# A change to a kernel

A Trainium2 kernel in Tile. Each change is traced through the code before it is run; then its result is given, and at the end why.

## The reference

~~~python
import numpy as np
import jax
import jax.numpy as jnp
def _softmax(x, axis=-1):
    return jax.nn.softmax(x, axis=axis)
def _gelu(x):
    return jax.nn.gelu(x, approximate=True)
def _silu(x):
    return jax.nn.silu(x)
def _sigmoid(x):
    return jax.nn.sigmoid(x)
def _layernorm(x, axis=-1, eps=1e-05):
    m = jnp.mean(x, axis=axis, keepdims=True)
    v = jnp.var(x, axis=axis, keepdims=True)
    return (x - m) / jnp.sqrt(v + eps)
def _scatter_add(tgt, idx, src, axis=0):
    return tgt.at[idx].add(src)
def _segment_sum(src, seg, n):
    return jax.ops.segment_sum(src, seg, n)
kernel_name = 'mk_recurrent_d1_jaxref_r4_6f8e87'
def setup_inputs(seed: int=0):
    np.random.seed(seed)
    _w = jnp.asarray
    def _L0_attn_setup():
        import jax, jax.numpy as jnp
        import numpy as np
        B, N, H = (1, 1024, 512)
        NH, HD = (16, H // 16)
        WINDOW = 1024
        EPS = 1e-06
        THETA = 10000.0
        NEG = -1e+30
        def rmsnorm(x, w):
            var = jnp.mean(jnp.square(x.astype(jnp.float32)), axis=-1, keepdims=True)
            return (x * jax.lax.rsqrt(var + EPS)).astype(w.dtype) * w
        def rotate_half(x):
            x1, x2 = (x[..., :x.shape[-1] // 2], x[..., x.shape[-1] // 2:])
            return jnp.concatenate((-x2, x1), axis=-1)
        key = jax.random.key(seed)
        k1, k2, k3 = jax.random.split(key, 3)
        x = jax.random.normal(k1, (B, N, H), dtype=jnp.float32)
        w_qkv = jax.random.normal(k2, (H, 3 * H), dtype=jnp.float32) * (1.0 / np.sqrt(H))
        w_out = jax.random.normal(k3, (H, H), dtype=jnp.float32) * (1.0 / np.sqrt(H))
        q_gamma = jnp.ones((HD,), dtype=jnp.float32)
        k_gamma = jnp.ones((HD,), dtype=jnp.float32)
        return {'x': x, 'w_qkv': w_qkv, 'w_out': w_out, 'q_gamma': q_gamma, 'k_gamma': k_gamma}
    _L0_attn_in = _L0_attn_setup()
    def _L0_ffn_setup():
        import jax, jax.numpy as jnp
        import numpy as np
        DIM = 512
        HID = 1408
        ZERO_POINT = 128.0
        def _qlinear(x, wq, scale):
            W = (wq.astype(jnp.float32) - ZERO_POINT) * scale[:, None]
            return jnp.einsum('bsd,hd->bsh', x, W)
        key = jax.random.key(seed)
        ks = jax.random.split(key, 7)
        B, S = (4, 512)
        sg = jax.random.uniform(ks[1], (HID,)) * (0.02 / np.sqrt(DIM)) + 0.0001
        su = jax.random.uniform(ks[3], (HID,)) * (0.02 / np.sqrt(DIM)) + 0.0001
        sd = jax.random.uniform(ks[5], (DIM,)) * (0.02 / np.sqrt(HID)) + 0.0001
        return {'x': jax.random.normal(ks[0], (B, S, DIM), dtype=jnp.float32), 'wq_gate': jax.random.randint(ks[2], (HID, DIM), 0, 64, dtype=jnp.int32), 's_gate': sg, 'wq_up': jax.random.randint(ks[4], (HID, DIM), 0, 64, dtype=jnp.int32), 's_up': su, 'wq_down': jax.random.randint(ks[6], (DIM, HID), 0, 64, dtype=jnp.int32), 's_down': sd}
    _L0_ffn_in = _L0_ffn_setup()
    _d = {'L0_attn_x': _L0_attn_in['x'], 'L0_attn_w_qkv': _L0_attn_in['w_qkv'], 'L0_attn_w_out': _L0_attn_in['w_out'], 'L0_attn_q_gamma': _L0_attn_in['q_gamma'], 'L0_attn_k_gamma': _L0_attn_in['k_gamma'], 'L0_ffn_wq_gate': _L0_ffn_in['wq_gate'], 'L0_ffn_s_gate': _L0_ffn_in['s_gate'], 'L0_ffn_wq_up': _L0_ffn_in['wq_up'], 'L0_ffn_s_up': _L0_ffn_in['s_up'], 'L0_ffn_wq_down': _L0_ffn_in['wq_down'], 'L0_ffn_s_down': _L0_ffn_in['s_down']}
    _x0 = _d['L0_attn_x']
    _d['L0_attn_x'] = jax.random.normal(jax.random.fold_in(jax.random.key(seed), 1), (4, 512, 512), dtype=_x0.dtype)
    del _x0
    return _d
def reference(L0_attn_x, L0_attn_w_qkv, L0_attn_w_out, L0_attn_q_gamma, L0_attn_k_gamma, L0_ffn_wq_gate, L0_ffn_s_gate, L0_ffn_wq_up, L0_ffn_s_up, L0_ffn_wq_down, L0_ffn_s_down):
    def _L0_attn_ref(x, w_qkv, w_out, q_gamma, k_gamma):
        import jax, jax.numpy as jnp
        import numpy as np
        B, N, H = (1, 1024, 512)
        NH, HD = (16, H // 16)
        WINDOW = 1024
        EPS = 1e-06
        THETA = 10000.0
        NEG = -1e+30
        def rmsnorm(x, w):
            var = jnp.mean(jnp.square(x.astype(jnp.float32)), axis=-1, keepdims=True)
            return (x * jax.lax.rsqrt(var + EPS)).astype(w.dtype) * w
        def rotate_half(x):
            x1, x2 = (x[..., :x.shape[-1] // 2], x[..., x.shape[-1] // 2:])
            return jnp.concatenate((-x2, x1), axis=-1)
        b, n, _ = x.shape
        qkv = jnp.einsum('bnh,hm->bnm', x, w_qkv)
        q, k, v = jnp.split(qkv, 3, axis=-1)
        q = q.reshape(b, n, NH, HD).transpose(0, 2, 1, 3)
        k = k.reshape(b, n, NH, HD).transpose(0, 2, 1, 3)
        v = v.reshape(b, n, NH, HD).transpose(0, 2, 1, 3)
        q = rmsnorm(q, q_gamma)
        k = rmsnorm(k, k_gamma)
        inv_freq = 1.0 / THETA ** (jnp.arange(0, HD, 2, dtype=jnp.float32) / HD)
        t = jnp.arange(n, dtype=jnp.float32)
        freqs = t[:, None] * inv_freq[None, :]
        emb = jnp.concatenate((freqs, freqs), axis=-1)
        cos = jnp.cos(emb)[None, None, :, :]
        sin = jnp.sin(emb)[None, None, :, :]
        q = q * cos + rotate_half(q) * sin
        k = k * cos + rotate_half(k) * sin
        kv_len = k.shape[-2]
        q_idx = jnp.arange(n)[:, None] + (kv_len - n)
        k_idx = jnp.arange(kv_len)[None, :]
        mask = (q_idx >= k_idx) & (q_idx - k_idx <= WINDOW)
        scores = jnp.einsum('bhqd,bhkd->bhqk', q, k) / np.sqrt(HD)
        scores = jnp.where(mask[None, None, :, :], scores, NEG)
        attn = jax.nn.softmax(scores, axis=-1)
        out = jnp.einsum('bhqk,bhkd->bhqd', attn, v)
        out = out.transpose(0, 2, 1, 3).reshape(b, n, H)
        return jnp.einsum('bnh,hm->bnm', out, w_out)
    def _L0_ffn_ref(x, wq_gate, s_gate, wq_up, s_up, wq_down, s_down):
        import jax, jax.numpy as jnp
        import numpy as np
        DIM = 512
        HID = 1408
        ZERO_POINT = 128.0
        def _qlinear(x, wq, scale):
            W = (wq.astype(jnp.float32) - ZERO_POINT) * scale[:, None]
            return jnp.einsum('bsd,hd->bsh', x, W)
        gate = _qlinear(x, wq_gate, s_gate)
        gate = jax.nn.silu(gate)
        up = _qlinear(x, wq_up, s_up)
        return _qlinear(gate * up, wq_down, s_down)
    x = L0_attn_x
    xn = _layernorm(x, axis=-1)
    s = _L0_attn_ref(xn, L0_attn_w_qkv, L0_attn_w_out, L0_attn_q_gamma, L0_attn_k_gamma)
    g = _silu(_L0_ffn_ref(xn, L0_ffn_wq_gate, L0_ffn_s_gate, L0_ffn_wq_up, L0_ffn_s_up, L0_ffn_wq_down, L0_ffn_s_down))
    x = x + s * g
    return x
_drawn_inputs = setup_inputs
def setup_inputs(seed=0):
    import zlib
    import numpy as np
    out = dict(_drawn_inputs(seed))
    spreads = {'L0_attn_q_gamma': (1.0, 0.6), 'L0_attn_k_gamma': (1.0, 0.6)}
    factors = {'L0_attn_w_qkv': 8.0,
     'L0_attn_w_out': 8.0,
     'L0_ffn_s_gate': 8.0,
     'L0_ffn_s_up': 8.0,
     'L0_ffn_s_down': 8.0}
    for name, (base, spread) in spreads.items():
        noise = np.random.default_rng([zlib.crc32(name.encode()), seed]).standard_normal(out[name].shape)
        drawn = base * np.exp(spread * noise) if base else spread * noise
        out[name] = jnp.asarray(drawn.astype(out[name].dtype))
    for name, factor in factors.items():
        out[name] = (out[name] * factor).astype(out[name].dtype)
    return out
~~~

## The kernel

This version passes the check below. Parts that the changes do not touch are left out, as marked.

~~~python
from contextlib import ExitStack
import numpy as np
import concourse.bass as bass
import concourse.tile as tile
from concourse import mybir
from concourse.bass import ts
from concourse.masks import make_identity
from concourse._compat import with_exitstack
F32 = mybir.dt.float32
F32R = mybir.dt.float32r
BF16 = mybir.dt.bfloat16
U32 = mybir.dt.uint32
# ... lines 13 to 18 left out
B, N, D = 4, 512, 512
NH, HD = 16, 32
HID = 1408
NT = N // P
# ... lines 23 to 58 left out
):
# ... lines 60 to 78 left out
    def bank_a(name):
        return ps_a.tile([P, 512], F32, tag="a", name=name)
    def bank_t(name):
        return ps_t.tile([P, 512], F32, tag="t", name=name)
# ... lines 83 to 151 left out
    def prepare_scales(srow, at):
        tp = bank_t("sps")
# ... lines 154 to 157 left out
            nc.vector.tensor_copy(gam[:, :, 1, lo : lo + half], gam[:, :, 0, hi : hi + half])
        tab_f = tab.rearrange("p t a c d -> p t (a c d)")
        gam_f = gam.rearrange("p a c d -> p (a c d)")
        nc.vector.tensor_tensor(
            tab_f, tab_f, gam_f.unsqueeze(1).to_broadcast([P, NT, 4 * HD]), ALU.mult
        )
    def preparations():
        down = 0
        for fs in chunks:
            for f in fs:
                for name, src, dst in (("g", wq_gate, wgT), ("u", wq_up, wuT)):
                    yield src[ts(f, P), :], NC, dst[:, :, ts(f, P)], f"{name}_{f}"
            while down <= fs[-1]:
                n = min(4, NF - down)
                for m in range(NC):
                    yield (
                        wq_down[ts(m, P), down * P : (down + n) * P],
                        n,
                        wdT[:, down : down + n, ts(m, P)],
                        f"d_{m}_{down}",
                    )
                down += n
    todo = list(preparations())
    n_prep = len(todo)
    largest = const.tile([P, n_prep], F32, name="largest")
    loaded, cast, finished = [], [], set()
    rooms = [piece(i) for i in range(NC)]
    rooms += [wout[:, i, :] for i in range(NC)] + [oT[:, g, :] for g in range(1, NC)]
    now = [0]
    def load_weights(n):
        for _ in range(n):
            if todo and rooms:
                src, k, dst, name = todo.pop(0)
                room = rooms.pop(0)
                raw = room[:, : k * P]
                nc.sync.dma_start(raw.bitcast(U32), src.bitcast(U32))
                loaded.append((now[0], room, raw, k, dst, name))
    def cast_weights():
        _, room, raw, k, dst, name = loaded.pop(0)
# ... lines 197 to 204 stand in the diff
                nc.tensor.transpose(bank[:, ts(i * 4 + c, P)], narrow[:, ts(c, P)], ident16)
        for i, (_, room, _, k, dst, name) in enumerate(blocks):
            at = len(finished)
            nc.vector.tensor_scalar(
                dst,
                bank[:, i * 4 * P : (i * 4 + k) * P].rearrange("p (c r) -> p c r", r=P),
                -ZERO_POINT,
                None,
                ALU.add,
                ALU.max,
                accum_out=largest[:, at : at + 1],
            )
# ... lines 217 to 227 stand in the diff
                cast_weights()
    def find_wide():
        assert len(finished) == n_prep
        row = small.tile([P, 1], F32, tag="row", name="largest_row")
        nc.vector.tensor_reduce(row, largest, AX.X, ALU.max)
        yield
        tp = bank_t("largest_t")
        nc.tensor.transpose(tp[0:1, 0:P], row, ident)
        nc.vector.tensor_reduce(row[0:1, :], tp[0:1, 0:P], AX.X, ALU.max)
        nc.vector.tensor_single_scalar(wide, row[0:1, :], EXACT_MAX, ALU.is_ge)
        yield
    units = [(b, g) for b in range(B) for g in range(NC)]
    qT = seq.tile([P, N], F32, name="qT")
    kT = seq.tile([P, N], F32, name="kT")
    xnT = seq.tile([P, NC, N], F32, name="xnT")
    xh = seq.tile([P, NC, N], F32R, name="xh")
    xl = seq.tile([P, NC, N], F32R, name="xl")
    acc = seq.tile([P, NT, D], F32, name="acc")
    h = seq.tile([P, FC, 2, N], F32R, name="h")
    minus_half = const.tile([P, 2 * HPG], F32, name="minus_half")
    nc.gpsimd.memset(minus_half, -0.5)
    def inverse_root(dst, a, eps):
        nc.gpsimd.tensor_scalar_add(dst, a, eps)
        nc.gpsimd.tensor_tensor(dst, dst, minus_half[:, : dst.shape[-1]], ALU.pow)
    class Norm:
        def __init__(self, b):
            self.b = b
            self.mv = small.tile([P, NT, 2], F32, tag="mv", name=f"mv_{b}")
            self.rstd = small.tile([P, NT], F32, tag="ln_rstd", name=f"ln_rstd_{b}")
        def stats(self, t):
            st = small.tile([P, nc.vector.BN_STATS_DIM], F32, tag="st", name=f"st_{self.b}_{t}")
            nc.vector.bn_stats(st, x_tiles[self.b, t])
            nc.vector.bn_aggr(self.mv[:, t, :], st)
        def roots(self, ts_):
            inverse_root(self.rstd[:, ts_], self.mv[:, ts_, 1], LN_EPS)
        def apply(self, t):
            xt = x_tiles[self.b, t]
            nc.vector.tensor_scalar(
                xt, xt, self.mv[:, t, 0:1], self.rstd[:, t : t + 1], ALU.subtract, ALU.mult
            )
        def turn(self, t):
            tp = bank_t(f"xnt_{self.b}_{t}")
            for c in range(NC):
                nc.tensor.transpose(tp[:, ts(c, P)], x_tiles[self.b, t][:, ts(c, P)], ident)
            nc.scalar.copy(xnT[:, :, ts(t, P)], tp.rearrange("p (c r) -> p c r", r=P))
        def cut(self, t, engine=nc.gpsimd):
            cols = ts(t, P)
            nc.scalar.copy(xh[:, :, cols], xnT[:, :, cols])
            engine.tensor_tensor(
                xl[:, :, cols], xnT[:, :, cols], xh[:, :, cols].bitcast(F32), ALU.subtract
            )
    squares = seq.tile([P, 2 * P], F32, name="squares")
    class Projection:
# ... lines 281 to 284 left out
        def product(self, t, other=False):
            bank = (bank_t if other else bank_a)(f"qkv_{self.b}_{self.g}_{t}")[:, : 3 * P]
            for c in range(NC):
                nc.tensor.matmul(
                    bank.rearrange("p (i d) -> p i d", i=3),
                    lhsT=xnT[:, c, ts(t, P)],
                    rhs=wqkv[:, c, :, self.g, :],
                    start=(c == 0),
                    stop=(c == NC - 1),
                )
            self.banks[t] = bank
        def square(self, t):
            nc.scalar.activation(squares, self.banks[t][:, : 2 * P], AF.Square)
        def keep(self, t):
            nc.scalar.copy(self.v[:, t, :], self.banks[t][:, 2 * P :])
        def rotate(self, t, squared=False, adder=nc.gpsimd):
            bank = self.banks[t]
            name = f"{self.b}_{self.g}_{t}"
            if not squared:
                self.square(t)
                self.keep(t)
            qk = qp.tile([P, 2 * P], F32, tag="qk", name=f"qk_{name}")
            qs = tp_.tile([P, 2 * P], F32, tag="qs", name=f"qs_{name}")
            def four(a):
                return a.rearrange("p (i h d) -> p i h d", i=2, d=HD)
            def table(k, cols):
                a = tab[:, t, :, k, cols]
                return a.unsqueeze(2).to_broadcast([P, 2, HPG, a.shape[-1]])
            bank4 = four(bank[:, : 2 * P])
            nc.vector.tensor_tensor(four(qk), bank4, table(0, slice(0, HD)), ALU.mult)
            for lo, hi in ((0, half), (half, 0)):
                lo, hi = slice(lo, lo + half), slice(hi, hi + half)
                nc.vector.tensor_tensor(
                    four(qs)[:, :, :, lo], bank4[:, :, :, hi], table(1, lo), ALU.mult
                )
            ss = small.tile([P, 2 * HPG], F32, tag="ss", name=f"ss_{name}")
            nc.vector.tensor_reduce(ss, heads(squares), AX.X, ALU.add)
            adder.tensor_tensor(qk, qk, qs, ALU.add)
            inverse_root(ss, ss, HD * RMS_EPS)
            nc.gpsimd.tensor_tensor(
                heads(qk), heads(qk), ss.unsqueeze(2).to_broadcast([P, 2 * HPG, HD]), ALU.mult
            )
            self.qk[t] = qk
        def turn(self):
            for i, dst in enumerate((qT, kT)):
                tp = bank_t(f"qkt{i}_{self.b}_{self.g}")
                for t in range(NT):
# ... lines 332 to 338 stand in the diff
            self.keys = (t + 1) * P
            self.id = f"{b}_{g}_{t}"
            self.per = min(HPG, N // self.keys)
            self.pieces, self.probs, self.turned = [], [], []
            self.before = None
            self.placed = swapped(b, g)
            self.first = self.way = None
            if self.placed or (t < 2 and (b, g) == units[-1]):
                self.first, self.way = (0, 1, 3, 7)[t], (6, 6, 8, 3)[t]
        def scores(self, banks=None, at=0):
            self.banks = []
            self.whole = banks or [bank_a(f"sc_{self.id}_{j}") for j in range(HPG)]
            for j in range(HPG):
                bank = self.whole[j][:, at : at + self.keys]
                rows = slice(j * HD, (j + 1) * HD)
                nc.tensor.matmul(
                    bank,
                    lhsT=qT[rows, ts(self.t, P)],
                    rhs=kT[rows, : self.keys],
                    start=True,
                    stop=True,
                )
                self.banks.append(bank)
            self.least = small.tile([P, HPG], F32, tag="least", name=f"least_{self.id}")
        def probabilities(self, *js):
            for j in js:
                if self.first is not None:
                    pr = piece(self.first, self.t + 1)[:, j * self.keys : (j + 1) * self.keys]
                else:
                    i = j % self.per
                    if i == 0:
                        self.pieces.append(next_piece("pr"))
                    pr = self.pieces[-1][:, i * self.keys : (i + 1) * self.keys]
                least = self.least[:, j : j + 1]
                nc.vector.tensor_tensor_reduce(
                    out=pr,
                    in0=self.banks[j],
                    in1=mask[:, N - self.keys :],
                    scale=float(HD),
                    scalar=3.0e38,
                    op0=ALU.add,
                    op1=ALU.min,
                    accum_out=least,
                )
                nc.scalar.activation(
                    pr,
                    pr,
                    AF.Exp,
                    bias=least,
                    scale=-1.0,
                    accum_out=self.sums[:, j, self.t : self.t + 1],
                )
                self.probs.append(pr)
        def turn(self, n, scalar):
            tp = bank_t(f"pt_{self.id}_{n}")
            pT = next_piece("pT")
            for i in range(self.per):
                for k in range(self.t + 1):
                    nc.tensor.transpose(
                        tp[:, ts(i * (self.t + 1) + k, P)],
                        self.probs[n * self.per + i][:, ts(k, P)],
                        ident,
                    )
            used = self.per * self.keys
            copy(scalar, pT[:, :used], tp[:, :used])
            self.turned += [
                pT[:, i * self.keys : (i + 1) * self.keys].rearrange("p (k q) -> p k q", q=P)
                for i in range(self.per)
            ]
        def blocks(self, *js):
            n = self.t + 1
            used = HPG * self.keys
# ... lines 411 to 415 left out
        def spread(self):
            used, n = HPG * self.keys, self.t + 1
# ... lines 418 to 425 left out
        def values(self):
            for k in range(self.t + 1):
                for j in range(HPG):
                    nc.tensor.matmul(
                        self.pv[j * HD : (j + 1) * HD, ts(self.t, P)],
                        lhsT=self.v[:, k, ts(j, HD)],
                        rhs=self.turned[j][:, k],
                        start=(k == 0),
                        stop=(k == self.t),
                    )
        def spread_sums(self, tiles=range(NT)):
            n, cols = len(tiles), slice(tiles[0] * P, (tiles[-1] + 1) * P)
            if tiles[0] == 0:
                self.sums_spread, self.rT = work(f"spread_{self.id}"), work(f"rT_{self.id}")
            sums = self.sums[:, :HPG, tiles[0] : tiles[0] + n]
# ... lines 441 to 459 left out
        def turn_sums(self, tiles=range(NT)):
            cols = slice(tiles[0] * P, (tiles[-1] + 1) * P)
            tp = bank_t(f"rt_{self.id}_{tiles[0]}")
            for t in tiles:
                nc.tensor.transpose(tp[:, ts(t, P)], self.sums_spread[:, ts(t, P)], ident)
            nc.scalar.copy(self.rT[:, cols], tp[:, cols])
        def divide(self, tiles=range(NT)):
            cols = slice(tiles[0] * P, (tiles[-1] + 1) * P)
            nc.vector.tensor_tensor(
                oT[:, self.g, cols], self.pv[:, cols], self.rT[:, cols], ALU.mult
            )
# ... lines 471 to 477 left out
    def hidden(b, f, i, other=False):
        assert "gu"[i] + f"_{f}" in finished
        bank = (bank_t if other else bank_a)(f"h{i}_{b}_{f}")
        w = (wgT, wuT)[i]
        for a in (xh, xl):
            for c in range(NC):
                nc.tensor.matmul(
# ... lines 485 to 487 left out
                    start=(c == 0 and a is xh),
                    stop=(c == NC - 1 and a is xl),
                )
        return bank
    def gate(b, f, bank):
        sil = work(f"sil_{b}_{f}")
        nc.scalar.activation(sil, bank, AF.Silu, scale=scales[:, f : f + 1])
        return sil
# ... lines 496 to 500 left out
    def contract_two(b, g):
        banks = [ps_d.tile([P, D], F32, tag="dn", name=f"dn_{b}_{g}_0"), bank_t(f"dn_{b}_{g}_1")]
        fs = chunks[g]
        assert all(f"d_{m}_{f - f % 4}" in finished for m in range(NC) for f in fs)
# ... lines 505 to 516 left out
    def contract(b, g, t, other=False):
        name = f"dn_{b}_{g}_{t}"
        bank = bank_t(name) if other else ps_d.tile([P, D], F32, tag="dn", name=name)
        fs = chunks[g]
        assert all(f"d_{m}_{f - f % 4}" in finished for m in range(NC) for f in fs)
        for i, f in enumerate(fs):
            for a in range(2):
                nc.tensor.matmul(
                    bank,
                    lhsT=h[:, i, a, ts(t, P)],
                    rhs=wdT[:, f, :],
                    start=(i == 0 and a == 0),
                    stop=(f == fs[-1] and a == 1),
                )
        return adding(b, g, t, bank)
    def adding(b, g, t, bank):
        def add():
            at = acc[:, t, :]
            if g == 0:
                nc.vector.tensor_copy(at, bank)
            else:
                nc.vector.tensor_tensor(at, bank, at, ALU.add)
            if (b, g) == units[-1]:
                nc.gpsimd.tensor_tensor(at, at, sdown, ALU.mult)
        return add
    class Result:
        def __init__(self, b):
            self.b, self.gates, self.banks, self.x = b, [], {}, {}
        def gate(self, t):
            at = acc[:, t, :]
            if self.b < B - 1:
                nc.vector.tensor_tensor(at, at, sdown, ALU.mult)
            o = xp.tile([P, D], F32, tag="x", name=f"o_{self.b}_{t}")
            nc.scalar.activation(o, at, AF.Silu)
            self.gates.append(o)
        def load(self, t):
            self.x[t] = xnT[:, t, :] if self.b == B - 1 else work(f"xr_{self.b}_{t}")
            nc.sync.dma_start(self.x[t], xf[ts(self.b * NT + t, P), :])
        def project(self, t, groups=range(NC)):
            if groups[0] == 0:
                self.banks[t] = bank_a(f"so_{self.b}_{t}")
            for g in groups:
                nc.tensor.matmul(
                    self.banks[t],
                    lhsT=oT[:, g, ts(t, P)],
                    rhs=wout[:, g, :],
                    start=(g == 0),
                    stop=(g == NC - 1),
                )
        def finish(self, t, cut=False):
            o = self.gates[t]
            for cols in (slice(0, D // 2), slice(D // 2, D)) if cut else (slice(0, D),):
                a = o[:, cols]
                nc.vector.tensor_tensor(a, self.banks[t][:, cols], a, ALU.mult)
                engine = nc.vector if cut else nc.gpsimd
                engine.tensor_tensor(a, a, self.x[t][:, cols], ALU.add)
        def store(self, t, cut=False):
            o = self.gates[t]
            for i, cols in enumerate((slice(0, D // 2), slice(D // 2, D)) if cut else (slice(0, D),)):
# ... lines 576 to 596 stand in the diff
            lambda: turned(3),
        ]
        for i, f in enumerate(chunks[g]):
            bank = hidden(b, f, 0, other=placed and i == 0)
            sil = gate(b, f, bank)
            if placed and i == 0:
                last.blocks(0, 1, 2)
# ... lines 604 to 610 stand in the diff
            if placed and i == 0:
                last.blocks(3)
                last.spread()
# ... lines 614 to 620 stand in the diff
            if last is None and f == chunks[g][-1]:
# ... lines 622 to 687 stand in the diff
                s[t].blocks(0, 1, 2, 3)
                s[t].spread()
        def beside(t):
            if result is not None:
                result.project(t)
                result.finish(t)
        def load(*tiles):
            if result is not None:
                for t in tiles:
                    result.load(t)
        def values():
            for t in range(NT - 1):
                s[t].values()
        if norm is not None:
            for t in range(NT):
                norm.cut(t)
        load(0)
# ... lines 705 to 734 stand in the diff
            blocks(2)
            fresh.product(0)
            fresh.rotate(0)
            blocks(1)
            if b == 0:
                weights(1)
        load(1, 2)
        for t in range(NT):
# ... lines 743 to 762 stand in the diff
        s[0].scores()
        s[1].scores(s[0].whole, s[0].keys)
        s[0].probabilities(0, 1, 2, 3)
        adds = contract_two(b, g)
        s[1].probabilities(0, 1, 2, 3)
        adds[0]()
        last.values()
        s[2].scores()
        adds[1]()
        s[2].probabilities(0, 1)
        add = contract(b, g, 2)
        last.divide()
        s[0].turn(0, scalar=True)
        s[2].probabilities(2)
        s[1].turn(0, scalar=True)
        s[2].probabilities(3)
        s[1].turn(1, scalar=False)
        add()
        s[0].values()
        s[1].values()
        s[3].scores()
        s[3].probabilities(0, 1)
        add = contract(b, g, 3)
        s[2].turn(0, scalar=False)
        s[3].probabilities(2)
        s[2].turn(1, scalar=False)
        s[3].probabilities(3)
        add()
        first, fourth = range(NT - 1), range(NT - 1, NT)
        s[3].spread_sums(first)
        s[3].spread_sums(fourth)
        for t in range(NT):
            result.gate(t)
        result.project(0, range(NC - 1))
        s[2].turn(2, scalar=False)
        s[2].turn(3, scalar=False)
        result.project(1, range(NC - 1))
        s[3].turn_sums(first)
        s[2].values()
        s[3].turn(0, scalar=False)
        s[3].divide(first)
        result.project(2, range(NC - 1))
        s[3].turn(1, scalar=False)
        result.project(0, range(NC - 1, NC))
        s[3].turn(2, scalar=True)
        result.finish(0)
        result.store(0)
        result.project(1, range(NC - 1, NC))
        s[3].turn_sums(fourth)
        s[3].turn(3, scalar=False)
        result.finish(1)
        result.store(1)
        result.project(2, range(NC - 1, NC))
        result.finish(2)
        result.store(2)
        s[3].values()
        s[3].divide(fourth)
        result.project(3, range(NC - 1))
        result.project(3, range(NC - 1, NC))
        result.finish(3, cut=True)
        result.store(3, cut=True)
    def prologue():
        norm, fresh = Norm(0), Projection(0, 0)
# ... lines 826 to 828 left out
        for t in range(NT):
            norm.stats(t)
            norm.roots(slice(t, t + 1))
            if t:
                norm.apply(t - 1)
                norm.turn(t - 1)
        norm.apply(NT - 1)
        prepare_table()
        norm.cut(0, nc.vector)
        norm.cut(1, nc.vector)
        fresh.product(0)
        fresh.rotate(0)
        norm.turn(NT - 1)
        norm.cut(2, nc.vector)
        norm.cut(3, nc.vector)
# ... lines 844 to 846 left out
        fresh.product(1)
        fresh.rotate(1)
        for _ in range(4):
            cast_weights()
        for t in range(2, NT):
            fresh.product(t)
            fresh.rotate(t)
            turn_weights()
        load_wqkv(slice(1, 2))
        now[0] += 1
        prepare_scales(*scales_in)
        return fresh
    fresh, last, norm, done = prologue(), None, None, None
    for u, (b, g) in enumerate(units):
        result = Result(b - 1) if g == 0 and b else None
        done = result or done
        beside = [[], [], []]
        if g == NC - 2 and b + 1 < B:
            for t in range(NT):
                load_x(b + 1, t)
            norm = Norm(b + 1)
            beside[1] += [lambda t=t: norm.stats(t) for t in (0, 1, 2)]
            beside[2].append(lambda: norm.stats(3))
            beside[2].append(lambda: norm.roots(slice(0, NT)))
        if g == NC - 1 and b + 1 < B:
            for i, tiles in enumerate(((0, 1), (2, 3))):
                beside[i] += [lambda t=t: norm.apply(t) for t in tiles]
        due = norm if g == NC - 1 and b + 1 < B else None
        hidden_window(b, g, last, fresh, result, due, beside)
        if g == 1 and b:
            for t in range(NT):
                done.store(t)
        if (b, g) == (0, NC - 1):
            finding = find_wide()
            next(finding)
            nc.sync.dma_start(sdown, s_down.partition_broadcast(P))
            nc.sync.dma_start(wout, w_out.rearrange("(c p) m -> p c m", p=P))
        if b == 0 and 2 + g < NC:
            load_wqkv(slice(2 + g, 3 + g))
        if (b, g) == (1, 1):
            next(finding)
        s = steps(b, g, fresh.v)
# ... lines 889 to 898 stand in the diff
        result.load(t)
    last_window(b, g, last, s, result)
@with_exitstack
def in_float32(
    ctx: ExitStack,
    tc: tile.TileContext,
    x: bass.AP,
    w_qkv: bass.AP,
    w_out: bass.AP,
    q_gamma: bass.AP,
    k_gamma: bass.AP,
    wq_gate: bass.AP,
    s_gate: bass.AP,
    wq_up: bass.AP,
    s_up: bass.AP,
    wq_down: bass.AP,
    s_down: bass.AP,
    rope: bass.AP,
    out: bass.AP,
):
    nc = tc.nc
    xf = x.rearrange("b t d -> (b t) d")
    of = out.rearrange("b t d -> (b t) d")
    const = ctx.enter_context(tc.tile_pool(name="const", bufs=1))
    xp = ctx.enter_context(tc.tile_pool(name="xp", bufs=2 * NT))
    xtp = ctx.enter_context(tc.tile_pool(name="xtp", bufs=1))
    seq = ctx.enter_context(tc.tile_pool(name="seq", bufs=4))
    pp = ctx.enter_context(tc.tile_pool(name="pp", bufs=6))
    ptp = ctx.enter_context(tc.tile_pool(name="ptp", bufs=6))
    wk = ctx.enter_context(tc.tile_pool(name="wk", bufs=8))
    small = ctx.enter_context(tc.tile_pool(name="small", bufs=4))
    ps_acc = ctx.enter_context(tc.tile_pool(name="ps_acc", bufs=4, space=PSUM))
    ps_mm = ctx.enter_context(tc.tile_pool(name="ps_mm", bufs=3, space=PSUM))
    ps_pv = ctx.enter_context(tc.tile_pool(name="ps_pv", bufs=1, space=PSUM))
    def work(name, dtype=F32):
        return wk.tile([P, N], dtype, tag="wk", name=name)
    def mm_bank(name):
        return ps_mm.tile([P, 512], F32, tag="mm", name=name)
# ... lines 937 to 945 left out
    def load_x(b):
        tiles = []
        for t in range(NT):
            xt = xp.tile([P, D], F32, tag="x", name=f"x_{b}_{t}")
            nc.sync.dma_start(xt, xf[ts(b * NT + t, P), :])
            tiles.append(xt)
        return tiles
# ... lines 953 to 997 left out
    def prepare(src, scale, n, dst, name):
# ... lines 999 to 1001 left out
        nc.vector.tensor_scalar(
            wf[:, : n * P], raw[:, : n * P], -ZERO_POINT, scale, ALU.add, ALU.mult
        )
        tp = mm_bank(f"wt_{name}")
# ... lines 1006 to 1048 left out
    def project_qkv(b, xnT):
# ... lines 1050 to 1052 left out
        def rotated(t):
# ... lines 1054 to 1067 left out
            for i in range(2):
                sq = work(f"sq_{b}_{t}_{i}")
                nc.scalar.activation(sq, banks[i], AF.Square)
                nc.vector.tensor_reduce(
                    ss[:, i, :], sq.rearrange("p (h d) -> p h d", d=HD), AX.X, ALU.add
                )
            nc.vector.tensor_scalar(ss, ss, 1.0 / HD, RMS_EPS, ALU.mult, ALU.add)
# ... lines 1075 to 1077 left out
            for i in range(2):
# ... lines 1079 to 1100 left out
                nc.gpsimd.tensor_tensor(qc, qc, qs, ALU.add)
                res.append(qc)
            return res
        def turn(t, pair):
            for i, dst in enumerate((qT, kT)):
                tp = mm_bank(f"qkt_{b}_{t}_{i}")
                for g in range(NC):
                    nc.tensor.transpose(tp[:, ts(g, P)], pair[i][:, ts(g, P)], ident)
                evacuate(dst[:, :, ts(t, P)], tp.rearrange("p (g r) -> p g r", r=P))
        before = None
        for t in range(NT):
            pair = rotated(t)
            if before is not None:
                turn(*before)
            before = (t, pair)
        turn(*before)
        return qT, kT, v
    def attention(b, qT, kT, v, between):
        oT = seq.tile([P, NC, N], F32, tag="seq", name=f"oT_{b}")
        sums, pvs = {}, {}
        def scores(g, t):
            if t == 0:
                sums[g] = small.tile([P, NT, HPG], F32, tag="sums", name=f"sums_{b}_{g}")
            keys = (t + 1) * P
            banks = []
            for j in range(HPG):
                bank = acc_bank(f"sc_{b}_{g}_{t}_{j}")
                rows = slice(j * HD, (j + 1) * HD)
                nc.tensor.matmul(
                    bank[:, :keys],
                    lhsT=qT[rows, g, ts(t, P)],
                    rhs=kT[rows, g, :keys],
# ... lines 1133 to 1138 left out
            for j in range(HPG):
                pr = pp.tile([P, N], F32, tag="pr", name=f"pr_{b}_{g}_{t}_{j}")
                nc.vector.tensor_tensor_reduce(
                    out=pr[:, :keys],
                    in0=banks[j][:, :keys],
                    in1=mask[:, N - keys :],
                    scale=1.0,
                    scalar=3.0e38,
                    op0=ALU.add,
# ... lines 1148 to 1150 left out
                nc.scalar.activation(
                    pr[:, :keys],
                    pr[:, :keys],
# ... lines 1154 to 1160 left out
        def values(g, t, probs):
            if t == 0:
                pvs[g] = ps_pv.tile([P, N], F32, tag="pv", name=f"pv_{b}_{g}")
            keys = (t + 1) * P
            turned = []
            for j in range(HPG):
                tp = mm_bank(f"pt_{b}_{g}_{t}_{j}")
                for k in range(t + 1):
                    nc.tensor.transpose(tp[:, ts(k, P)], probs[j][:, ts(k, P)], ident)
                pT = ptp.tile([P, N], F32, tag="pT", name=f"pT_{b}_{g}_{t}_{j}")
                evacuate(pT[:, :keys], tp[:, :keys])
                turned.append(pT)
            for k in range(t + 1):
                for j in range(HPG):
                    head = g * HPG + j
                    nc.tensor.matmul(
                        pvs[g][j * HD : (j + 1) * HD, ts(t, P)],
                        lhsT=v[:, k, ts(head, HD)],
                        rhs=turned[j][:, ts(k, P)],
                        start=(k == 0),
                        stop=(k == t),
                    )
            if t == NT - 1:
                finish(g)
# ... lines 1185 to 1197 left out
        before = None
        for g in range(NC):
            for t in range(NT):
                probs = scores(g, t)
                between()
                if before is not None:
                    values(*before)
                before = (g, t, probs)
        values(*before)
# ... lines 1207 to 1221 left out
    def ffn(b, xnT, s, x_tiles):
# ... lines 1223 to 1240 left out
        def contract(f, h):
            for t in range(NT):
                nc.tensor.matmul(
                    down[t],
                    lhsT=h[:, ts(t, P)],
                    rhs=wdT[:, f, :],
                    start=(f == 0),
                    stop=(f == NF - 1),
                )
        before = None
        for f in range(NF):
            h = hidden(f)
            if before is not None:
                contract(*before)
            before = (f, h)
        contract(*before)
        for t in range(NT):
# ... lines 1258 to 1260 left out
            nc.gpsimd.tensor_tensor(o, o, x_tiles[t], ALU.add)
# ... lines 1262 to 1313 left out
~~~

## The check

Each version is built for the chip and then run in the instruction-level simulator with its race detector on. The run must end, and the outputs must be finite and agree with the reference within bounds. A version can fail by a data race, a semaphore race, a deadlock, NaN or inf, wrong values, a read of memory that it has not written, or a refusal by the build. The simulator fills memory that was never written with NaN and refuses most reads of bytes that still belong to an earlier tile. Tile gives a tile its slot at its first write; tiles of one tag take their slots in the order in which the code first writes them, while other ready work may be reordered; a deadlock over slots is found when the kernel is built. The race detector takes semaphore waits and drains, with what follows from them, as order. Queue order serves between TensorE's matmuls and transposes, except in the row-tile case below; on another engine it does not order a compute instruction's write after an earlier compute instruction's read, whatever the distance. It also counts as data races, when nothing orders them, two engines on one PSUM bank and 32-partition quadrant, reads included; two matmuls from different row tiles of one tiling mode into one bank and quadrant; and two Pool instructions in which different Q7 cores both read or both write the same 16 partitions, the cores being counted from each operand's start partition. A wait on an engine's compute instruction covers its earlier compute instructions. Most reads of SBUF or PSUM bytes last written under another tensor's name are refused, padding included.

## Change 1, to the kernel above

~~~diff
--- before.py
+++ after.py
@@ -197,8 +197,8 @@
         narrow = raw.bitcast(BF16)[:, : k * P]
         nc.scalar.copy(narrow, raw.bitcast(U32))
         cast.append((now[0], room, narrow, k, dst, name))
-    def turn_weights(n=2):
-        bank = bank_t(f"wt_{len(finished)}").bitcast(BF16)
+    def turn_weights(n=2, bank=bank_t):
+        bank = bank(f"wt_{len(finished)}").bitcast(BF16)
         blocks = [cast.pop(0) for _ in range(n)]
         for i, (_, room, narrow, k, _, _) in enumerate(blocks):
             for c in range(k):
@@ -217,11 +217,11 @@
             if at >= NC:
                 rooms.append(room)
             finished.add(name)
-    def weights(n=2):
+    def weights(n=2, bank=bank_t):
         now[0] += 1
         ready = [c for c in cast[:n] if now[0] - c[0] >= 1]
         if ready:
-            turn_weights(len(ready))
+            turn_weights(len(ready), bank)
         load_weights(n)
         for _ in range(n):
             if loaded and now[0] - loaded[0][0] >= 2:
@@ -332,7 +332,7 @@
                     nc.tensor.transpose(tp[:, ts(t, P)], self.qk[t][:, ts(i, P)], ident)
                 copy(i == 0, dst, tp)
     def swapped(b, g):
-        return units[0] < (b, g) < units[-1]
+        return (b, g) < units[-1]
     class Step:
         def __init__(self, b, g, t, v, sums, pv):
             self.b, self.g, self.t, self.v, self.sums, self.pv = b, g, t, v, sums, pv
@@ -576,21 +576,15 @@
                 queue = nc.scalar if i else nc.sync
                 queue.dma_start(of[ts(self.b * NT + t, P), cols], o[:, cols])
     def hidden_window(b, g, last, fresh, result, norm, beside):
-        placed = last is not None and last.placed
+        placed = last is not None
         far = placed and g > 0 and (b, g) != units[-1]
-        if result is not None and not placed:
-            result.gate(0)
-        def drain(i):
-            if last is not None and not placed:
-                last.turn(i, scalar=False)
-                last.turn(i + 1, scalar=True)
         def turned(*tiles):
             if norm is not None:
                 for t in tiles:
                     norm.turn(t)
         fills = [
-            lambda: drain(0),
-            lambda: drain(2),
+            lambda: None,
+            lambda: None,
             lambda: (last.send_sums() if far else last.spread_sums(), fresh.turn()) if last is not None else None,
             lambda: turned(0, 1),
             lambda: turned(2),
@@ -604,7 +598,7 @@
             if fills:
                 fills.pop(0)()
             if result is not None:
-                for t in ((), (0, 1))[i] if placed else (2 * i + 1,):
+                for t in ((), (0, 1))[i]:
                     result.gate(t)
             bank = hidden(b, f, 1, other=placed and f == chunks[g][-1])
             gated(sil, f, bank, h[:, i])
@@ -614,7 +608,7 @@
             if fills:
                 fills.pop(0)()
             if result is not None:
-                for t in ((), (2, 3))[i] if placed else ((2,), ())[i]:
+                for t in ((), (2, 3))[i]:
                     result.gate(t)
             for e in beside[i]:
                 e()
@@ -622,66 +616,8 @@
                 fresh.turn()
             if b == 0:
                 weights()
-        if last is not None and not far:
+        if placed and not far:
             last.turn_sums()
-            if not placed:
-                last.values()
-    def attention_window(b, g, last, s, fresh, norm):
-        def halves(*tiles):
-            if norm is not None:
-                for t in tiles:
-                    norm.cut(t)
-        def project(t):
-            fresh.product(t)
-        def rotate(t):
-            fresh.rotate(t)
-        def beside(t):
-            weights()
-        s[0].scores()
-        s[1].scores(s[0].whole, s[0].keys)
-        s[0].probabilities(0, 1, 2, 3)
-        add = contract(b, g, 0)
-        s[1].probabilities(0)
-        add()
-        s[1].probabilities(1, 2, 3)
-        if last is not None:
-            last.divide()
-        add = contract(b, g, 1, other=True)
-        halves(0, 1)
-        s[0].turn(0, scalar=False)
-        project(0)
-        add()
-        rotate(0)
-        beside(0)
-        add = contract(b, g, 2)
-        s[0].values()
-        s[2].scores()
-        add()
-        s[2].probabilities(0, 1, 2, 3)
-        s[1].turn(0, scalar=True)
-        s[1].turn(1, scalar=False)
-        project(1)
-        rotate(1)
-        halves(2, 3)
-        beside(1)
-        add = contract(b, g, 3)
-        s[1].values()
-        s[3].scores()
-        add()
-        s[3].probabilities(0, 1)
-        s[2].turn(0, scalar=True)
-        s[3].probabilities(2)
-        s[2].turn(1, scalar=False)
-        s[3].probabilities(3)
-        project(2)
-        s[2].turn(2, scalar=True)
-        s[2].turn(3, scalar=False)
-        rotate(2)
-        beside(2)
-        project(3)
-        s[2].values()
-        rotate(3)
-        beside(3)
     def placed_window(b, g, last, s, fresh, norm, result):
         def blocks(*ts_):
             for t in ts_:
@@ -705,30 +641,30 @@
         s[0].scores()
         s[1].scores(s[0].whole, s[0].keys)
         s[0].probabilities(0, 1, 2, 3)
-        if g == 0:
+        if result is not None:
             fresh.product(0, other=True)
             fresh.square(0)
         adds = contract_two(b, g)
         s[1].probabilities(0, 1, 2, 3)
         adds[0]()
-        if last.placed:
+        if last is not None:
             last.values()
         s[2].scores()
         adds[1]()
-        if g == 0:
+        if result is not None:
             last.divide()
         elif norm is None:
             blocks(0)
         s[2].probabilities(0, 1, 2, 3)
         add = contract(b, g, 2)
-        if g == 0:
+        if result is not None:
             blocks(0)
             fresh.rotate(0, squared=True)
             fresh.keep(0)
             blocks(2, 1)
             add()
         else:
-            if last.placed:
+            if last is not None:
                 last.receive_sums()
             if norm is not None:
                 blocks(0)
@@ -743,20 +679,21 @@
             if t:
                 fresh.product(t, other=t == NT - 1 or (g > 0 and b > 0 and t == NT - 2))
                 fresh.rotate(t, adder=nc.vector if norm is not None and t == NT - 1 else nc.gpsimd)
-            if t == 1 and g:
+            if t == 1 and result is None:
                 add()
-                last.divide()
+                if last is not None:
+                    last.divide()
             if b == 0 and t:
-                weights(1)
+                weights(1, bank_a if t == NT - 2 else bank_t)
             beside(t)
             if t == 1:
                 load(3)
-        if g == 0:
+        if result is not None:
             values()
         s[3].scores()
         s[3].probabilities(0, 1, 2, 3)
         contract(b, g, 3)()
-        if g:
+        if result is None:
             values()
     def last_window(b, g, last, s, result):
         turns.update(pr=3, pT=0)
@@ -889,10 +826,7 @@
         if u + 1 == len(units):
             break
         fresh = Projection(*units[u + 1])
-        if swapped(b, g):
-            placed_window(b, g, last, s, fresh, due, result)
-        else:
-            attention_window(b, g, last, s, fresh, due)
+        placed_window(b, g, last, s, fresh, due, result)
         last = s[3]
     result = Result(B - 1)
     for t in range(NT):
~~~

### Trace

1. The diff, hunk by hunk.
 - `turn_weights` and `weights` take a bank constructor, so the bf16 transpose bank may carry tag "a" instead of "t".
 - `swapped` now covers (0,0), so its Steps take `first`/`way` pieces (0,1,3,7)/(6,6,8,3).
 - `hidden_window`: `placed` becomes `last is not None`. `drain`, the unplaced gate indices and the closing `last.values()` go.
 - `attention_window` goes, and with it four `weights()` calls of n=2.
 - `placed_window`: tests on `g` become tests on `result`, and `last` is guarded. One `weights(1)` uses `bank_a`.
 - The main loop always calls `placed_window`.

2. Control flow at (0,0). There `last`, `result` and `norm` are None. In `hidden_window`, `placed` and `far` are false. The first two fills are empty and the third yields None. `if last is None and f == chunks[g][-1]` leads to `fresh.turn()`. `if placed and not far` skips `turn_sums`. In `placed_window`, `elif norm is None: blocks(0)` runs, the else branch skips `receive_sums`, and blocks(2), product(0), rotate(0) and blocks(1) follow. At t=1 `add()` is the closure of `contract(b, g, 2)`, and divide is guarded. No attribute of None is touched.

3. For b > 0 and g = 0, `result` is always a Result. For g > 0 it is None. So `result is not None` equals the old `g == 0` on every unit that used this window before. Those tests choose as before.

4. Is any work of unit (0,0) lost or done twice? In window (0,1), `last` is the (0,0) Step with t=3, now placed. `last.blocks(0, 1, 2)`, `last.blocks(3)` and `last.spread()` run at i=0. `far` is true, so `send_sums` runs, then `last.values()`, `receive_sums` and `divide` in the window. Steps 0 to 2 had blocks and spread, and `if result is None: values()` does their products. Each happens once. The removed `drain` and `last.values()` served only unplaced steps.

5. Do pieces collide with staged weights? `rooms` begins with piece(0) to piece(3). `if at >= NC: rooms.append(room)` retires the rooms of the first four finished blocks. The prologue calls `turn_weights()` at t=2 and t=3, which finishes the first four blocks before (0,0). Pieces are then free. Each Step writes HPG*keys columns from `first` before its blocks are read. Closed on the printed lines; the bodies of `blocks` and `spread` are left out.

6. The new bank. At t=2 with b=0, product(2) takes `bank_a`, rotate(2) reads it, then the weight bank takes tag "a". product(3) is `other=True`, and s[3].scores takes four of tag "a" later. Every earlier holder's readers precede in code, so slot waits point backwards. Two blocks fill 8*128 bf16 columns, 2048 bytes, one bank; here n is 1. VectorE reads the bank and TensorE writes it, both legal. Transposes overwrite and later groups begin with `start`, so stale written-bits do no harm.

7. Weight preparation is slower now; are the asserts met? `((), (0, 1))[i]` allows two entries in chunks[0]. With 11 blocks and `beside[2]` used at g=2, the fit is 2,3,3,3. The preparation order gives 8 blocks for chunk 0 (d_0 included), 18 through d_4, 24 through f=7, 30 through f=10, and 34 with d_8. Window (0,0) used to process up to 8 and now processes 4.

8. The prologue lines 826 to 828 and 844 to 846 are left out. The printed four casts with two turns give 4 finished and no cast pending. Two hidden calls would then reach only 6, while the contraction of (0,0) asserts 8 in the passing version. So the omitted lines add casts or turns. Take a likely state: 6 finished, 2 cast, 11 loaded, `now`=1.
 - Hidden (0,0): finished 8, then 10. Window (0,0), four calls of 1: 11, 12, 13, 14.
 - Hidden (0,1): f=2 needs 10. The calls give 15, 17, 19; f=3 needs 12 and f=4 needs 14. The contraction needs 18: met by 19.
 - Window (0,1): 20 to 23. Hidden (0,2): f=5 needs 20; the calls give 25, 27, 29.
 - Window (0,2): 30 to 33. Hidden (0,3): 34 after the first call; `find_wide` asserts 34. Met.
 A poorer start of 8 finished after hidden (0,0), with casts pending, still gives 12, 18, 22, 28, 32, 34. Only a start with few blocks loaded would miss 18.

9. Do staging rooms in `oT` meet the attention output? Rooms are first in, first out. After the four pieces, block i uses room (i-4)%7 over wout 0 to 3 and oT 1 to 3. oT[:, 1] therefore holds blocks 8, 15, 22 and 29. Block 29 is the thirtieth. `last.divide()` of (0,1) writes oT[:, 1] in window (0,2) at t=1, after that window's first `weights(1)` and before the next. In the state of step 8 that first call finishes number 30 and so frees the room just in time. In the poorer start only 29 would be finished, and the divide would overwrite cast bytes of block 29. oT[:, 2] last holds block 30 and is divided in (0,3), after the assert of 34. Block 31 in oT[:, 3] is done too. Blocks 32 and 33 go to wout, which is loaded after hidden (0,3). The deciding prologue lines are not printed, so this stays a narrow margin and not a finding.

10. Remaining places. contract_two at (0,0) uses a "dn" bank and a "t" bank, as in (0,1), and g=0 takes `tensor_copy` in `adding`, so `acc` is written before it is read. s[0] and s[1] share banks at disjoint columns, with head j in the same row tile, so no two row tiles write one bank. `halves` mattered only with norm, which is None at (0,0). No tile is added in SBUF.

11. Weighing. Control flow, banks and handover of (0,0) close. The riskiest access is `divide` into oT[:, 1] beside staged weights. The first `weights(1)` of window (0,2) closes it if the prologue leaves about ten blocks finished after hidden (0,0). Failing that, wrong values would be the first suspect, then an assert. The forecast is a pass, with that reserve.

Verdict before the run: it passes the check (chance of passing: 68 in 100).

### Result

The version produced NaN or inf.

~~~text
NonfiniteError: wt_29_1396 has 109 nan elements, 0.16632080078125%
~~~

## Trying a fix

Step 9 found it, in its poorer start: `wt_29_1396` is block 29, staged in `oT[:, 1]`, and its 109 NaN are float32 halves read as bf16. `last.divide()` must follow the t=1 `weights(1)` call; moving it keeps every block count and bank.

~~~diff
--- before.py
+++ after.py
@@ -682,8 +682,8 @@
             if t == 1 and result is None:
                 add()
-                if last is not None:
-                    last.divide()
             if b == 0 and t:
                 weights(1, bank_a if t == NT - 2 else bank_t)
+            if t == 1 and result is None and last is not None:
+                last.divide()
             beside(t)
             if t == 1:
~~~

With 28 blocks finished before window (0,2), its first two `weights(1)` calls finish blocks 28 and 29, so the divide then meets a free room, and Tile holds its write behind the transposes. Counts, asserts and bank order stay, and the divide still precedes `values()`. The remaining risk is a shortfall of pending casts, which would leave block 29 for t=2, or a later fault that the NaN hid. Both look small. Chance of passing: 86 in 100.

The patched version passed the check.

The pass bears out that the NaN came from the order of the divide and the weight turn. It does not show the left-out prologue's counts, and the patched version was not run on a chip. The patch cures the fault and keeps the whole change. It gives up only the earlier place of the divide at t=1. The forecast's 28 finished blocks rest on left-out prologue lines. No other printed place needs mending.

## Why change 1 failed

A staging room must be read before its owner writes it. The room comes from the `rooms` list, which borrows `oT[:, g, :]` for g from 1. Tile faithfully keeps the order in which the code writes the accesses, so a divide written before the transposes destroys the staged bytes without a race. Before the change, the attention window of (0,0) gave up to 8 blocks, which put the queue ahead of the divide. A chip would be harmed too, since the order is fixed in the program.

The trace in hindsight. Step 9 found the exact overwrite: "In the poorer start only 29 would be finished, and the divide would overwrite cast bytes of block 29". Step 8 had steered away from it by assuming "6 finished, 2 cast, 11 loaded".

The printed prologue turns only 2 × 2 = 4 blocks, and two hidden calls of 2 add at most 4. The printed calls thus reach at most 8, the least that the assert in `contract_two` allows. A state of 10 needs an extra turn that no printed line shows. Reaching 8 also needs casts from left-out prologue lines; the NaN in `wt_29` and the pass of the patch fit 28 finished blocks before window (0,2), the count that a start of 8 gives. With 8, step 8's own chain 12, 18, 22, 28 was the one to follow. Step 8 treated the asserts as the only deadline, although the divide comes earlier than the assert of 34. The patched version keeps that chain and moves the deadline back by one call.

Step 11 then forecast a pass from the favourable start, and named wrong values as the first suspect. It missed that fp32 halves read as bf16 give NaN.

To carry over. When a change slows a preparation queue whose staging rooms are borrowed from a later buffer, count the blocks finished before each first write of that buffer, from the lowest start the printed asserts allow, and not only against the asserts.
